# Layer-norm decoder block: quantised product, int4 SiLU FFN, grouped attention, routed experts

A Trainium2 kernel in raw Bass, and a series of changes to it. Each change is traced through the code, then its result is given.

The kernel runs a whole block on one core with hand-placed semaphores: sync loads data, gpsimd scales and normalises, scalar evaluates activations and cuts 16-bit high halves, vector computes statistics and low halves, and tensor multiplies. The context and the projection and expert weights arrive as 32 items through the two slots of `ring`; `ring_in`, `cut_hi` and `cut_lo` order load, high cut, low cut and the reuse of a slot, which after items 4 and 5 waits on `q2_ready` instead. The matrix products printed here are formed by `three` as high-high, high-low and low-high matmuls into a PSUM bank. The FFN walks HT = 11 hidden tiles with buffers chosen by `par`, and attention walks 8 * G = 128 score tiles through four rows of `xn`. In attention, `scored`, `masked`, `exped`, `inverted`, `p_ready`, `p_turned`, `p_hi`, `p_lo` and `pv_done` carry each tile from engine to engine.

## The inputs

The reference program's inputs, by name, type and shape:

~~~text
x: float32 [2, 256, 512]
ctx_4096: float32 [2, 512, 512]
mask_1x1xSxS2_ff0: float32 [1, 1, 256, 512]
L0_xattn_x1_scale: float32 [1]
L0_xattn_x1_zp: float32 [1]
L0_xattn_x2_scale: float32 [1]
L0_xattn_x2_zp: float32 [1]
L0_ffn_w1: int32 [5504, 64]
L0_ffn_s1: float32 [11008]
L0_ffn_w2: int32 [5504, 64]
L0_ffn_s2: float32 [11008]
L0_ffn_w3: int32 [5504, 64]
L0_ffn_s3: float32 [11008]
L1_xattn_q_proj_w: float32 [4096, 512]
L1_xattn_k_proj_w: float32 [1024, 512]
L1_xattn_v_proj_w: float32 [1024, 512]
L1_xattn_o_proj_w: float32 [512, 4096]
L1_xattn_q_norm_w: float32 [128]
L1_xattn_k_norm_w: float32 [128]
L1_ffn_gate_w: float32 [8, 512]
L1_ffn_gate_b: float32 [8]
L1_ffn_expert_w: float32 [8, 512, 512]
L1_ffn_expert_b: float32 [8, 512]
~~~

## The kernel

This version passes the check below. Parts that the changes do not touch are left out, as marked.

~~~python
from contextlib import ExitStack
import concourse.bass as bass
from concourse import mybir
ALU = mybir.AluOpType
ACT = mybir.ActivationFunctionType
AX = mybir.AxisListType
F32 = mybir.dt.float32
F16 = mybir.dt.float16
BF16 = mybir.dt.bfloat16
I32 = mybir.dt.int32
P = 128
B, S, S2, D = 2, 256, 512, 512
T = B * S // P
C = D // P
KT = S2 // P
HEADS, KV, HD = 32, 8, 128
REP = HEADS // KV
G = KV * B
QT = S // P
GROUP = 64
HIDDEN = 1376
HT = -(-HIDDEN // P)
EXPERTS = 8
EPS = 1e-5
W_SCALE = 64.0
P_SCALE = 1024.0
O_SCALE = 16.0
ROUND = 12582912.0
MID = 128.0
BIG = 3.0e38
CTX_T, WK, NAT, WV, WQ, WO, WE = [0, 2], [1, 3], [4, 5], [6, 7], 8, 16, 24
ITEMS = 32
ITEM = 2048
CUT_V, CUT_Q, CUT_O, CUT_E = 4, 6, 14, 22
FFN_INT, FFN_SC = 1024, 1536
def kernel_program(nc, x_in, stream, ffn_int, ffn_scale, mask_in, small_in, shift_in, ident_in, bias_in, out):
    with ExitStack() as ctx:
        def sem(name):
            return ctx.enter_context(nc.semaphore(name))
        arena = ctx.enter_context(nc.sbuf_tensor("arena", [P, 204 * 256], F32))
        def at(kib, n, dtype):
            words = n if dtype in (F32, I32) else n // 2
            a = arena[:, kib * 256:kib * 256 + words]
            return a if dtype == F32 else a.bitcast(dtype)
# ... lines 45 to 90 left out
        def sb(name, shape, dtype):
            return ctx.enter_context(nc.sbuf_tensor(name, shape, dtype))
# ... lines 93 to 119 left out
        bank = [ctx.enter_context(nc.psum_tensor(f"bank{i}", [P, 512], F32)) for i in range(8)]
# ... lines 121 to 159 left out
        v_cut_lo = sem("v_cut_lo")
        nibbles = sem("nibbles")
        floated = sem("floated")
        w_scaled = sem("w_scaled")
        w13_cut_hi = sem("w13_cut_hi")
        w13_cut_lo = sem("w13_cut_lo")
        w2_cut_hi = sem("w2_cut_hi")
        w2_cut_lo = sem("w2_cut_lo")
        ab_done = sem("ab_done")
        exp_a = sem("exp_a")
        silu_step = sem("silu_step")
        h_ready = sem("h_ready")
        h_cut_hi = sem("h_cut_hi")
        h_cut_lo = sem("h_cut_lo")
        ffn_tile = sem("ffn_tile")
        ffn_out = sem("ffn_out")
        scored = sem("scored")
        masked = sem("masked")
        exped = sem("exped")
        inverted = sem("inverted")
# ... lines 180 to 196 left out
        def wait(eng, s, count):
            if not (isinstance(count, int) and count <= 0):
                eng.wait_ge(s, count)
        def item_of(cut):
            return cut if cut < CUT_V else cut + 2
        def chunks(a):
            return a.rearrange("p (c n) -> p c n", c=C)
        def cut_target(cut, par):
            if cut in (0, 2):
                b = cut // 2
                return cT_hi[:, :, b * S2:(b + 1) * S2], cT_lo[:, :, b * S2:(b + 1) * S2]
            if cut in (1, 3):
                return chunks(wk_hi[:, cut // 2, :]), chunks(wk_lo[:, cut // 2, :])
            return chunks(wv_hi[:, cut - CUT_V, :]), chunks(wv_lo[:, cut - CUT_V, :])
        def k_units(eng, step, after_first=None, after_third=None):
            for half in range(2):
                step(half, 0, 0)
# ... lines 214 to 228 left out
        def _(sp):
            sp.dma_start(x_res, x_in.rearrange("(t p) d -> p t d", p=P)).then_inc(x_loaded, 16)
            def load_item(r, slot, count):
                if isinstance(r, int) and r < 2:
                    pass
                elif isinstance(r, int) and r < 6:
                    sp.wait_ge(cut_lo, r - 1)
                elif isinstance(r, int) and r < 8:
                    sp.wait_ge(q2_ready, r - 5)
                else:
                    sp.wait_ge(cut_lo, count)
                sp.dma_start(ring[:, slot, :], stream[r]).then_inc(ring_in[slot], 16)
            def load_ffn(j, par):
                wait(sp, w_scaled, j - 1)
                sp.dma_start(raw_int[par], ffn_int[j]).then_inc(ffn_in[par], 16)
                sp.dma_start(raw_sc[par], ffn_scale[j]).then_inc(ffn_in[par], 16)
            load_item(0, 0, 0)
            load_item(1, 1, 0)
            sp.dma_start(small[:], small_in).then_inc(const_in, 16)
            sp.dma_start(shift[:], shift_in).then_inc(const_in, 16)
            sp.dma_start(ident[:], ident_in).then_inc(const_in, 16)
            load_item(2, 0, 0)
            load_item(3, 1, 0)
            load_ffn(0, 0)
            load_item(4, 0, 0)
            load_item(5, 1, 0)
            load_ffn(1, 1)
            load_item(6, 0, 0)
            load_item(7, 1, 0)
            load_item(8, 0, 5)
            load_item(9, 1, 6)
            with sp.Fori(1, HT // 2) as m:
                load_ffn(2 * m, 0)
                load_ffn(2 * m + 1, 1)
            load_ffn(HT - 1, 0)
            sp.wait_ge(w_scaled, HT - 1)
            sp.dma_start(mask, mask_in.rearrange("(q p) n -> p q n", p=P)).then_inc(mask_loaded, 16)
            with sp.Fori(5, WE // 2) as m:
                load_item(2 * m, 0, 2 * m - 3)
                load_item(2 * m + 1, 1, 2 * m - 2)
            sp.wait_ge(scored, 8 * G)
            sp.dma_start(bias_f, bias_in).then_inc(bias_loaded, 16)
            with sp.Fori(WE // 2, ITEMS // 2) as m:
                load_item(2 * m, 0, 2 * m - 3)
                load_item(2 * m + 1, 1, 2 * m - 2)
            for t in range(T):
                sp.wait_ge(e_added, T * (EXPERTS - 1) + t + 1)
                sp.dma_start(out[t * P:(t + 1) * P, :], x_res[:, t, :]).then_inc(out_stored, 16)
            sp.wait_ge(out_stored, 16 * T)
        @block.gpsimd
        def _(pool):
            steps = [0]
            def then(ins):
                steps[0] += 1
                ins.then_inc(pool_step, 1)
                pool.wait_ge(pool_step, steps[0])
            pool.wait_ge(cst_ready, 1)
            pool.wait_ge(ln_rstd, 1)
            for t in range(T):
                then(nc.gpsimd.tensor_scalar(xn[:, t, :], x_res[:, t, :], ln_mv[:, t, 0:1], ln_r[:, t:t + 1],
                                             ALU.subtract, ALU.mult))
                then(nc.gpsimd.tensor_scalar(xn[:, t, :], xn[:, t, :], cst[:, 0:1], small[:, 1:2],
                                             ALU.mult, ALU.add))
                nc.gpsimd.tensor_scalar(xn[:, t, :], xn[:, t, :], 255.0, 0.0, ALU.min, ALU.max).then_inc(x_scaled, 1)
            for b in range(B):
                pool.wait_ge(ring_in[NAT[b] % 2], 16 * (NAT[b] // 2 + 1))
                raw = ring[:, NAT[b] % 2, :]
                then(nc.gpsimd.tensor_scalar(raw, raw, cst[:, 1:2], small[:, 3:4], ALU.mult, ALU.add))
                nc.gpsimd.tensor_scalar(raw, raw, 255.0, 0.0, ALU.min, ALU.max).then_inc(nat_scaled, 1)
            def scale_weights(j, par):
                pool.wait_ge(floated, j + 1)
                pool.wait_ge(ffn_in[par], 16 * (j + 2 - par))
                nc.gpsimd.tensor_tensor(w13_f, w13_f, raw_sc[par][:, 0:1024], ALU.mult)
                nc.gpsimd.tensor_tensor(w2_f[par], w2_f[par], raw_sc[par][:, 1024:1536],
                                        ALU.mult).then_inc(w_scaled, 1)
            scale_weights(0, 0)
            scale_weights(1, 1)
            with pool.Fori(1, HT // 2) as m:
                scale_weights(2 * m, 0)
                scale_weights(2 * m + 1, 1)
            scale_weights(HT - 1, 0)
            def normalise(k, u):
                pool.wait_ge(inverted, k + 1)
                nc.gpsimd.tensor_tensor(xn[:, u % 4, :], xn[:, u % 4, :],
                                        inv_p[:, u % 4:u % 4 + 1].broadcast_to([P, S2]),
                                        ALU.mult).then_inc(p_ready, 1)
            with pool.Fori(0, G) as g:
                for u in range(8):
                    normalise(8 * g + u, u)
        @block.scalar
        def _(act):
            def cut(c, par, target, scale):
                r = item_of(c) if isinstance(c, int) else c + 2
                act.wait_ge(ring_in[par], (r // 2 + 1) * 16 if isinstance(r, int) else 8 * (r - par) + 16)
                nc.scalar.activation(target, chunks(ring[:, par, :]), ACT.Copy, scale=scale).then_inc(cut_hi, 1)
            def layer_norm_std(stage, t0, t1):
                act.wait_ge(ln_stats, T * stage + t1)
                nc.scalar.activation(ln_sd[:, t0:t1], ln_mv[:, t0:t1, 1], ACT.Sqrt, bias=eps[:]).then_inc(ln_std, 1)
            def turned_x(stage):
                for t in range(T):
                    act.wait_ge(xT_turned, T * (stage - 1) + t + 1)
                    nc.scalar.activation(xT_hi[:, :, t * P:(t + 1) * P],
                                         bank[4 + t][:].rearrange("p (c n) -> p c n", c=C),
                                         ACT.Copy).then_inc(xT_cut_hi, 1)
            def norm_square(n, par, square):
                act.wait_ge(n_proj, n + 1)
                wait(act, n_sumsq, n - 1)
                nc.scalar.activation(square[:, par, :], bank[par][:], ACT.Square,
                                     scale=1.0 / W_SCALE).then_inc(n_square, 1)
                act.wait_ge(n_sumsq, n + 1)
                nc.scalar.activation(rms[:, par, :], sumsq[:, par, :], ACT.Sqrt, bias=eps[:],
                                     scale=1.0 / HD).then_inc(n_rms, 1)
            def norm_hi(n, par, target, weight):
                act.wait_ge(n_turned, n + 1)
                nc.scalar.activation(target, bank[2 + par][:].rearrange("p (h n) -> p h n", h=REP), ACT.Copy,
                                     scale=weight).then_inc(n_hi, 1)
            act.wait_ge(cst_ready, 1)
            layer_norm_std(0, 0, T)
            cut(0, 0, cut_target(0, 0)[0], 1.0)
            cut(1, 1, cut_target(1, 1)[0], W_SCALE)
            def k_tail(half, i, par):
                norm_hi(8 * half + i, par, kT_hi[:, REP * half:REP * half + REP, bass.ds(i * P, P)], cst[:, 11:12])
            def k_step(half, i, par):
                norm_square(8 * half + i, par, k_square)
                if isinstance(i, int) and i == 0:
                    if half:
                        k_tail(half - 1, 7, 1)
                else:
                    k_tail(half, i - 1, 1 - par)
# ... lines 358 to 363 left out
            act.wait_ge(const_in, 48)
            nc.scalar.activation(gate_hi[:], small[:, 24:56], ACT.Copy, scale=W_SCALE).then_inc(cst_ready, 1)
            for t in range(T):
                layer_norm_std(1, t, t + 1)
            def v_step(half, i, par):
                act.wait_ge(v_proj, 8 * half + i + 1)
                nc.scalar.activation(v_hi[:, REP * half:REP * half + REP, bass.ds(i * P, P)],
                                     bank[par][:].rearrange("p (h n) -> p h n", h=REP), ACT.Copy,
                                     scale=1.0 / W_SCALE).then_inc(v_cut_hi, 1)
            def to_float(j, par):
                act.wait_ge(nibbles, j + 1)
                wait(act, w13_cut_lo, j)
                nc.scalar.activation(w13_f, nib[:, 0:1024], ACT.Copy)
                wait(act, w2_cut_lo, j - 1)
                nc.scalar.activation(w2_f[par], nib[:, 1024:1536], ACT.Copy).then_inc(floated, 1)
            def w13_hi_part(j, par):
                act.wait_ge(w_scaled, j + 1)
                wait(act, ab_done, j - 1)
                nc.scalar.activation(w13_hi[par], w13_f, ACT.Copy, scale=W_SCALE).then_inc(w13_cut_hi, 1)
            def w2_hi_part(j, par):
                act.wait_ge(w_scaled, j + 1)
                wait(act, ffn_tile, j - 1)
                nc.scalar.activation(w2_hi[par], w2_f[par], ACT.Copy, scale=W_SCALE).then_inc(w2_cut_hi, 1)
            with act.Fori(0, 4) as m:
                v_step(0, 2 * m, 0)
# ... lines 389 to 395 left out
            w2_hi_part(0, 0)
            v_step(1, 6, 0)
            to_float(1, 1)
            v_step(1, 7, 1)
            w13_hi_part(1, 1)
            def ffn_step(j, par):
                if not (isinstance(j, int) and j + 2 >= HT):
                    to_float(j + 2, par)
                act.wait_ge(ab_done, j + 1)
                wait(act, h_ready, j)
                nc.scalar.activation(xn[:, 0, :], bank[2 * par][:], ACT.Exp, scale=-1.0 / W_SCALE).then_inc(exp_a, 1)
                act.wait_ge(h_ready, j + 1)
                wait(act, ffn_tile, j - 1)
                nc.scalar.activation(h_hi[par], xn[:, 3, :], ACT.Copy).then_inc(h_cut_hi, 1)
                if not (isinstance(j, int) and j + 2 >= HT):
                    w13_hi_part(j + 2, par)
                if not (isinstance(j, int) and j + 1 >= HT):
                    w2_hi_part(j + 1, 1 - par)
            ffn_step(0, 0)
            ffn_step(1, 1)
            with act.Fori(1, 4) as m:
                ffn_step(2 * m, 0)
                ffn_step(2 * m + 1, 1)
            for j in range(8, HT):
                ffn_step(j, j % 2)
            def q_cut(kv, par):
                wait(act, n_proj, 16 + 4 * kv - 4)
                cut(CUT_Q + kv, par, chunks(wq_hi[par]), W_SCALE)
            def q_target(flat, kv, t):
                base = kv * (B * REP * S) + (t // QT) * (REP * S)
                return flat[:, bass.ds(base, REP * S)].rearrange("p (h n) -> p h n", h=REP)[
                    :, :, (t % QT) * P:(t % QT + 1) * P]
            def q_tail(kv, t):
                norm_hi(16 + 4 * kv + t, t % 2, q_target(q_hi, kv, t), cst[:, 10:11])
            def q_group(kv, par):
                for t in range(T):
                    norm_square(16 + 4 * kv + t, t % 2, xn[:, 2:4, :])
                    if t:
                        q_tail(kv, t - 1)
                    elif not (isinstance(kv, int) and kv == 0):
                        q_tail(kv - 1, T - 1)
                    if t == 1 and not (isinstance(kv, int) and kv + 1 >= KV):
                        q_cut(kv + 1, 1 - par)
# ... lines 439 to 449 left out
            q_tail(7, T - 1)
            def o_hi_part(m, pair):
                act.wait_ge(pv_done, m + 1)
                nc.scalar.activation(q_hi[:, bass.ds(m * 512, 512)], bank[6 + pair][:], ACT.Copy,
                                     scale=O_SCALE / P_SCALE).then_inc(o_hi, 1)
            def attend(g, u):
                k = 8 * g + u
                first, last = isinstance(g, int) and g == 0, isinstance(g, int) and g == G
                if u == 0 and not (isinstance(g, int) and g < 2):
                    o_hi_part(2 * g - 3, 1)
                if u == 4 and not first:
                    o_hi_part(2 * g - 2, 0)
                if not last:
                    act.wait_ge(masked, k + 1)
                    nc.scalar.activation(xn[:, u % 4, :], xn[:, u % 4, :], ACT.Exp, bias=nmax[:, u % 4:u % 4 + 1],
                                         scale=-1.0, accum_out=psum_p[:, u % 4:u % 4 + 1]).then_inc(exped, 1)
                if not (first and u < 3) and not (last and u >= 3):
                    w = (u + 5) % 8
                    act.wait_ge(p_turned, k - 2)
                    if u >= 3:
                        wait(act, pv_done, 2 * g + w // 4 - 1)
                    else:
                        wait(act, pv_done, 2 * g - 2)
                    pair, h, qt = w // 4, w // 2 % 2, w % 2
                    nc.scalar.activation(pT_hi[pair][:, :, h * S + qt * P:h * S + (qt + 1) * P],
                                         bank[4 + w % 2][:].rearrange("p (k n) -> p k n", k=KT),
                                         ACT.Copy, scale=P_SCALE).then_inc(p_hi, 1)
            for u in range(8):
                attend(0, u)
            for u in range(8):
                attend(1, u)
            with act.Fori(2, G) as g:
                for u in range(8):
                    attend(g, u)
            for u in range(8):
                attend(G, u)
            o_hi_part(2 * G - 1, 1)
            def o_cut(kv, par):
                wait(act, o_group, kv - 1)
                cut(CUT_O + kv, par, chunks(wo_hi[par]), W_SCALE)
            def e_cut(j, par):
                wait(act, e_unit, T * (j - 1))
                cut(CUT_E + j, par, chunks(wq_hi[par]), W_SCALE)
# ... lines 493 to 506 left out
        def _(dve):
            steps = [0]
            def then(ins):
                steps[0] += 1
                ins.then_inc(dve_step, 1)
                dve.wait_ge(dve_step, steps[0])
            def cut(c, par, hi, lo, scale):
                dve.wait_ge(cut_hi, c + 1)
                nc.vector.scalar_tensor_tensor(lo, chunks(ring[:, par, :]), scale, hi, ALU.mult,
                                               ALU.subtract).then_inc(cut_lo, 1)
            def cut_k(c):
                hi, lo = cut_target(c, 0)
                cut(c, item_of(c) % 2, hi, lo, 1.0 if c in (0, 2) else W_SCALE)
            def layer_norm_stats(t):
                then(nc.vector.bn_stats(ln_st[:, t, :], x_res[:, t, :]))
                nc.vector.bn_aggr(ln_mv[:, t, :], ln_st[:, t, :]).then_inc(ln_stats, 1)
            def layer_norm_out(stage, t):
                dve.wait_ge(ln_std, 1 + T * (stage - 1) + t + 1)
                then(nc.vector.reciprocal(ln_r[:, t:t + 1], ln_sd[:, t:t + 1]))
                nc.vector.tensor_scalar(xn[:, t, :], x_res[:, t, :], ln_mv[:, t, 0:1], ln_r[:, t:t + 1],
                                        ALU.subtract, ALU.mult).then_inc(xn_ready, 1)
            def turned_x(stage):
                for t in range(T):
                    dve.wait_ge(xT_cut_hi, T * (stage - 1) + t + 1)
                    nc.vector.tensor_tensor(xT_lo[:, :, t * P:(t + 1) * P],
                                            bank[4 + t][:].rearrange("p (c n) -> p c n", c=C),
                                            xT_hi[:, :, t * P:(t + 1) * P], ALU.subtract).then_inc(xT_cut_lo, 1)
            def norm_scale(n, par, square, unit):
                dve.wait_ge(n_square, n + 1)
                nc.vector.tensor_reduce(sumsq[:, par, :], square[:, par, :].rearrange("p (h n) -> p h n", h=REP),
                                        AX.X, ALU.add).then_inc(n_sumsq, 1)
                dve.wait_ge(n_rms, n + 1)
                nc.vector.reciprocal(inv_rms[:, par, :], rms[:, par, :]).then_inc(n_inv, 1)
                dve.wait_ge(n_inv, n + 1)
                wait(dve, n_turned, n - 1)
# ... lines 542 to 546 left out
            def norm_lo(n, par, hi, lo, weight):
                dve.wait_ge(n_hi, n + 1)
                nc.vector.scalar_tensor_tensor(lo, bank[2 + par][:].rearrange("p (h n) -> p h n", h=REP), weight,
                                               hi, ALU.mult, ALU.subtract).then_inc(n_lo, 1)
            nc.vector.memset(ones_b[:], 1.0)
            nc.vector.memset(eps[:], EPS)
# ... lines 553 to 558 left out
            then(nc.vector.tensor_scalar(cst[:, 4:5], small[:, 3:4], -1.0, MID, ALU.mult, ALU.add))
            then(nc.vector.tensor_tensor(cst[:, 5:6], cst[:, 3:4], cst[:, 4:5], ALU.mult))
            then(nc.vector.tensor_scalar(cst[:, 5:6], cst[:, 5:6], float(S2), None, ALU.mult))
            nc.vector.tensor_scalar(cst[:, 10:12], small[:, 4:6], float(HD) ** -0.25, None,
                                    ALU.mult).then_inc(cst_ready, 1)
            dve.wait_ge(x_loaded, 16)
            for t in range(T):
                layer_norm_stats(t)
            dve.wait_ge(ln_std, 1)
            nc.vector.reciprocal(ln_r[:], ln_sd[:]).then_inc(ln_rstd, 1)
            cut_k(0)
            cut_k(1)
            def k_tail(half, i, par):
                hs = slice(REP * half, REP * half + REP)
                norm_lo(8 * half + i, par, kT_hi[:, hs, bass.ds(i * P, P)], kT_lo[:, hs, bass.ds(i * P, P)],
                        cst[:, 11:12])
            def k_step(half, i, par):
                norm_scale(8 * half + i, par, k_square, k_unit)
                if isinstance(i, int) and i == 0:
# ... lines 578 to 582 left out
            def quantise():
                for t in range(T):
                    dve.wait_ge(x_scaled, t + 1)
                    then(nc.vector.tensor_scalar(q1[:, t, :], xn[:, t, :], ROUND, ROUND + MID, ALU.add,
                                                 ALU.subtract))
                    nc.vector.tensor_reduce(row_sum[:, t:t + 1], q1[:, t, :], AX.X, ALU.add).then_inc(q1_ready, 1)
                for b in range(B):
                    dve.wait_ge(nat_scaled, b + 1)
                    nc.vector.tensor_scalar(q2[:, b, :, :], chunks(ring[:, NAT[b] % 2, :]), ROUND, ROUND + MID,
                                            ALU.add, ALU.subtract).then_inc(q2_ready, 1)
            k_units(dve, k_step, lambda: cut_k(2), lambda: cut_k(3))
            k_tail(1, 7, 1)
            for t in range(T):
                dve.wait_ge(q1_turned, t + 1)
                nc.vector.tensor_copy(q1T[:, :, t * P:(t + 1) * P],
                                      bank[4 + t % 2][:].bitcast(BF16)[:, 0:KT * P].rearrange(
                                          "p (k n) -> p k n", k=KT)).then_inc(q1T_ready, 1)
            cut_k(4)
            then(nc.vector.tensor_scalar(row_term[:], row_sum[:], cst[:, 4:5], cst[:, 5:6], ALU.mult, ALU.add))
# ... lines 602 to 618 left out
            def v_step(half, i, par):
                hs = slice(REP * half, REP * half + REP)
                dve.wait_ge(v_cut_hi, 8 * half + i + 1)
                nc.vector.scalar_tensor_tensor(v_lo[:, hs, bass.ds(i * P, P)],
                                               bank[par][:].rearrange("p (h n) -> p h n", h=REP), 1.0 / W_SCALE,
                                               v_hi[:, hs, bass.ds(i * P, P)], ALU.mult,
                                               ALU.subtract).then_inc(v_cut_lo, 1)
            def unpack(j, par):
                dve.wait_ge(ffn_in[par], 16 * (j + 2 - par))
                wait(dve, floated, j)
                words = raw_int[par][:, 0:512].rearrange("p (m h) -> p m h", m=4)
                out13 = nib[:, 0:1024].rearrange("p (m b h) -> p m b h", m=4, b=2)
                for b in range(2):
                    nc.vector.tensor_scalar(out13[:, :, b, :], words, shift[:, 4 + b:5 + b], 28,
                                            ALU.logical_shift_left, ALU.arith_shift_right)
                out2 = nib[:, 1024:1536].rearrange("p (q r) -> p q r", r=4)
                for r in range(4):
                    ins = nc.vector.tensor_scalar(out2[:, :, r], raw_int[par][:, 512 + 128 * r:640 + 128 * r],
                                                  shift[:, r:r + 1], 28, ALU.logical_shift_left,
                                                  ALU.arith_shift_right)
                ins.then_inc(nibbles, 1)
            def w13_lo_part(j, par):
                dve.wait_ge(w13_cut_hi, j + 1)
                nc.vector.scalar_tensor_tensor(w13_lo[par], w13_f, W_SCALE, w13_hi[par], ALU.mult,
                                               ALU.subtract).then_inc(w13_cut_lo, 1)
            def w2_lo_part(j, par):
                dve.wait_ge(w2_cut_hi, j + 1)
                nc.vector.scalar_tensor_tensor(w2_lo[par], w2_f[par], W_SCALE, w2_hi[par], ALU.mult,
                                               ALU.subtract).then_inc(w2_cut_lo, 1)
            with dve.Fori(0, 4) as m:
                v_step(0, 2 * m, 0)
# ... lines 650 to 655 left out
            w13_lo_part(0, 0)
            w2_lo_part(0, 0)
            unpack(1, 1)
            v_step(1, 6, 0)
            v_step(1, 7, 1)
            w13_lo_part(1, 1)
            def ffn_step(j, par):
                if not (isinstance(j, int) and j + 2 >= HT):
                    unpack(j + 2, par)
                dve.wait_ge(exp_a, j + 1)
                wait(dve, silu_step, 3 * j)
                nc.vector.tensor_scalar(xn[:, 0, :], xn[:, 0, :], 1.0, None, ALU.add).then_inc(silu_step, 1)
                dve.wait_ge(silu_step, 3 * j + 1)
                nc.vector.reciprocal(xn[:, 1, :], xn[:, 0, :]).then_inc(silu_step, 1)
                dve.wait_ge(silu_step, 3 * j + 2)
                nc.vector.tensor_tensor(xn[:, 2, :], bank[2 * par][:], xn[:, 1, :], ALU.mult).then_inc(silu_step, 1)
                dve.wait_ge(silu_step, 3 * j + 3)
                wait(dve, h_cut_lo, j)
                nc.vector.scalar_tensor_tensor(xn[:, 3, :], xn[:, 2, :], W_SCALE ** -2, bank[2 * par + 1][:],
                                               ALU.mult, ALU.mult).then_inc(h_ready, 1)
                dve.wait_ge(h_cut_hi, j + 1)
                nc.vector.tensor_tensor(h_lo[par], xn[:, 3, :], h_hi[par], ALU.subtract).then_inc(h_cut_lo, 1)
                if not (isinstance(j, int) and j + 2 >= HT):
                    w13_lo_part(j + 2, par)
                if not (isinstance(j, int) and j + 1 >= HT):
                    w2_lo_part(j + 1, 1 - par)
            ffn_step(0, 0)
            ffn_step(1, 1)
            with dve.Fori(1, 4) as m:
                ffn_step(2 * m, 0)
                ffn_step(2 * m + 1, 1)
            for j in range(8, HT):
                ffn_step(j, j % 2)
            def residual(stage, done, per, banks, scale):
                for t in range(T + 1):
                    if t < T:
# ... lines 692 to 698 left out
            def q_cut(kv, par):
                cut(CUT_Q + kv, par, chunks(wq_hi[par]), chunks(wq_lo[par]), W_SCALE)
            def q_target(flat, kv, t):
                base = kv * (B * REP * S) + (t // QT) * (REP * S)
                return flat[:, bass.ds(base, REP * S)].rearrange("p (h n) -> p h n", h=REP)[
                    :, :, (t % QT) * P:(t % QT + 1) * P]
            def q_tail(kv, t):
                norm_lo(16 + 4 * kv + t, t % 2, q_target(q_hi, kv, t), q_target(q_lo, kv, t), cst[:, 10:11])
            def q_group(kv, par):
                for t in range(T):
                    norm_scale(16 + 4 * kv + t, t % 2, xn[:, 2:4, :], xn[:, 0:2, :])
                    if t:
                        q_tail(kv, t - 1)
                    elif not (isinstance(kv, int) and kv == 0):
                        q_tail(kv - 1, T - 1)
                    if t == 1 and not (isinstance(kv, int) and kv + 1 >= KV):
                        q_cut(kv + 1, 1 - par)
            q_cut(0, 0)
            turned_x(2)
            q_group(0, 0)
            q_group(1, 1)
            with dve.Fori(1, 3) as m:
                q_group(2 * m, 0)
                q_group(2 * m + 1, 1)
            q_group(6, 0)
            q_group(7, 1)
            q_tail(7, T - 1)
            def o_lo_part(m, pair):
                dve.wait_ge(o_hi, m + 1)
                nc.vector.scalar_tensor_tensor(q_lo[:, bass.ds(m * 512, 512)], bank[6 + pair][:],
                                               O_SCALE / P_SCALE, q_hi[:, bass.ds(m * 512, 512)], ALU.mult,
                                               ALU.subtract).then_inc(o_lo, 1)
            def attend(g, u):
                k = 8 * g + u
                first, last = isinstance(g, int) and g == 0, isinstance(g, int) and g == G
                if u == 0 and not (isinstance(g, int) and g < 2):
                    o_lo_part(2 * g - 3, 1)
                if u == 4 and not first:
                    o_lo_part(2 * g - 2, 0)
                if not (first and u < 2) and not (last and u > 1):
                    wait(dve, exped, k - 1)
                if not last:
                    dve.wait_ge(scored, k + 1)
                    wait(dve, p_turned, k - 3)
                    if first and u == 0:
                        dve.wait_ge(mask_loaded, 16)
                if not (first and u < 2) and not (last and u > 1):
                    v = (u + 2) % 4
                    nc.vector.reciprocal(inv_p[:, v:v + 1], psum_p[:, v:v + 1]).then_inc(inverted, 1)
                if not last:
                    nc.vector.tensor_tensor_reduce(xn[:, u % 4, :], bank[u % 4][:], mask[:, u % 2, :], -1.0, BIG,
                                                   ALU.add, ALU.min, nmax[:, u % 4:u % 4 + 1]).then_inc(masked, 1)
                if not (first and u < 3) and not (last and u >= 3):
                    w = (u + 5) % 8
                    pair, h, qt = w // 4, w // 2 % 2, w % 2
                    dve.wait_ge(p_hi, k - 2)
                    cols = slice(h * S + qt * P, h * S + (qt + 1) * P)
                    nc.vector.scalar_tensor_tensor(pT_lo[pair][:, :, cols],
                                                   bank[4 + w % 2][:].rearrange("p (k n) -> p k n", k=KT), P_SCALE,
                                                   pT_hi[pair][:, :, cols], ALU.mult,
                                                   ALU.subtract).then_inc(p_lo, 1)
            for u in range(8):
                attend(0, u)
            for u in range(8):
                attend(1, u)
            with dve.Fori(2, G) as g:
                for u in range(8):
                    attend(g, u)
            for u in range(8):
                attend(G, u)
            o_lo_part(2 * G - 1, 1)
            def o_cut(kv, par):
                cut(CUT_O + kv, par, chunks(wo_hi[par]), chunks(wo_lo[par]), W_SCALE)
            def e_cut(j, par):
                cut(CUT_E + j, par, chunks(wq_hi[par]), chunks(wq_lo[par]), W_SCALE)
            with dve.Fori(0, KV // 2) as m:
                o_cut(2 * m, 0)
                o_cut(2 * m + 1, 1)
            e_cut(0, 0)
            e_cut(1, 1)
            dve.wait_ge(cst_ready, 2)
            then(nc.vector.scalar_tensor_tensor(gate_lo[:], small[:, 24:56], W_SCALE, gate_hi[:], ALU.mult,
                                                ALU.subtract))
            residual(3, o_out, 1, bank[0:4], 1.0 / (W_SCALE * O_SCALE))
            turned_x(3)
            gate_bias, index = small[:, 8:16], small[:, 16:24]
            for t in range(T):
                dve.wait_ge(logits, T)
                then(nc.vector.scalar_tensor_tensor(lg[:, t, :], bank[0][:, t * EXPERTS:(t + 1) * EXPERTS],
                                                    1.0 / W_SCALE, gate_bias, ALU.mult, ALU.add))
            then(nc.vector.tensor_reduce(top[:], lg[:], AX.X, ALU.max))
            for t in range(T):
                then(nc.vector.tensor_scalar(cand[:, t, :], lg[:, t, :], top[:, t:t + 1], float(EXPERTS),
                                             ALU.is_lt, ALU.mult))
                then(nc.vector.tensor_tensor(cand[:, t, :], cand[:, t, :], index, ALU.add))
            then(nc.vector.tensor_reduce(first[:], cand[:], AX.X, ALU.min))
            for t in range(T):
# ... lines 796 to 801 left out
            then(nc.vector.scalar_tensor_tensor(bias_hl[1], bias_f[:], W_SCALE, bias_hl[0], ALU.mult, ALU.subtract))
            dve.wait_ge(choice_turned, 1)
            nc.vector.tensor_copy(oneT, bank[1][0:EXPERTS, :].rearrange("e (t n) -> e t n", t=T)).then_inc(
                choice_T, 1)
            for t in range(T):
                dve.wait_ge(bias_out, t + 1)
                nc.vector.scalar_tensor_tensor(x_res[:, t, :], bank[2 + t % 2][:], 1.0 / W_SCALE,
                                               x_res[:, t, :], ALU.mult, ALU.add).then_inc(bias_added, 1)
            dve.wait_ge(bias_added, T)
            def expert(j):
                for t in range(T):
                    dve.wait_ge(e_unit, T * j + t + 1)
                    wait(dve, e_added, T * (j - 1) + t + 1)
                    nc.vector.scalar_tensor_tensor(x_res[:, t, :], bank[4 + t][:], onehot_s[:, t, bass.ds(j, 1)],
                                                   x_res[:, t, :], ALU.mult, ALU.add).then_inc(e_added, 1)
            expert(0)
            expert(1)
            with dve.Fori(1, EXPERTS // 2) as m:
                e_cut(2 * m, 0)
                expert(2 * m)
                e_cut(2 * m + 1, 1)
                expert(2 * m + 1)
        @block.tensor
        def _(pe):
            def three(out_ap, pairs, start=True, stop=True):
                n = 0
                for (w_hi, w_lo), (m_hi, m_lo) in pairs:
                    for w, m in ((w_hi, m_hi), (w_hi, m_lo), (w_lo, m_hi)):
                        mm = nc.tensor.matmul(out_ap, w, m, start=start and n == 0,
                                              stop=stop and n == 3 * len(pairs) - 1, skip_group_check=True)
                        n += 1
                return mm
            def turn_x(stage):
                for t in range(T):
                    pe.wait_ge(xn_ready, T * (stage - 1) + t + 1)
                    for c in range(C):
                        mm = nc.tensor.transpose(bank[4 + t][:, c * P:(c + 1) * P], xn[:, t, c * P:(c + 1) * P],
                                                 ident[:])
                    mm.then_inc(xT_turned, 1)
            def norm_turn(n, par, unit):
                pe.wait_ge(n_unit, n + 1)
# ... lines 843 to 847 left out
            def kv_project(i, par, half, w_hi, w_lo):
                tile = bass.ds(i * P, P)
                return three(bank[par][:], [((cT_hi[:, c, tile], cT_lo[:, c, tile]),
                                             (w_hi[:, half, c * 512:(c + 1) * 512],
                                              w_lo[:, half, c * 512:(c + 1) * 512])) for c in range(C)])
# ... lines 853 to 860 left out
            pe.wait_ge(const_in, 48)
            k_units(pe, k_step, None, lambda: pe.wait_ge(cut_lo, 3))
            norm_turn(15, 1, k_unit)
            for t in range(T):
# ... lines 865 to 883 left out
            def v_step(half, i, par):
                n = 8 * half + i
                wait(pe, v_cut_lo, n - 1)
                kv_project(i, par, half, wv_hi, wv_lo).then_inc(v_proj, 1)
# ... lines 888 to 934 left out
            def q_group(kv, par):
                pe.wait_ge(cut_lo, CUT_Q + kv + 1)
                for t in range(T):
                    n = 16 + 4 * kv + t
                    wait(pe, n_unit, n - 1)
                    tok = slice(t * P, (t + 1) * P)
                    three(bank[t % 2][:], [((xT_hi[:, c, tok], xT_lo[:, c, tok]),
                                            (wq_hi[par][:, c * 512:(c + 1) * 512],
                                             wq_lo[par][:, c * 512:(c + 1) * 512])) for c in range(C)]
                          ).then_inc(n_proj, 1)
                    if not (isinstance(n, int) and n == 16):
                        norm_turn(n - 1, 1 - t % 2, xn[:, 0:2, :])
# ... lines 947 to 953 left out
            def attend(g, u):
                k = 8 * g + u
                first, last = isinstance(g, int) and g == 0, isinstance(g, int) and g == G
                if not last:
                    wait(pe, masked, k - 3)
                    h, qt = u // 2, u % 2
                    off = g * (REP * S) + h * S + qt * P
                    three(bank[u % 4][:], [((q_hi[:, bass.ds(off, P)], q_lo[:, bass.ds(off, P)]),
                                            (kT_flat[0][:, bass.ds(g * S2, S2)],
                                             kT_flat[1][:, bass.ds(g * S2, S2)]))]).then_inc(scored, 1)
                if not (first and u < 3) and not (last and u >= 3):
                    w = (u + 5) % 8
                    pe.wait_ge(p_ready, k - 2)
                    wait(pe, p_lo, k - 4)
                    for c in range(KT):
                        mm = nc.tensor.transpose(bank[4 + w % 2][:, c * P:(c + 1) * P],
                                                 xn[:, w % 4, c * P:(c + 1) * P], ident[:])
                    mm.then_inc(p_turned, 1)
                if not first:
                    pair, c = u // 4, u % 4
                    if c == 0:
                        pe.wait_ge(p_lo, 8 * g - 4 if pair == 0 else 8 * g)
                        wait(pe, o_lo, 2 * g - 3 + pair)
                    off = (g - 1) * S2 + c * P
                    mm = three(bank[6 + pair][:], [((v_flat[0][:, bass.ds(off, P)], v_flat[1][:, bass.ds(off, P)]),
                                                    (pT_hi[pair][:, c, :], pT_lo[pair][:, c, :]))],
                               start=(c == 0), stop=(c == KT - 1))
                    if c == KT - 1:
                        mm.then_inc(pv_done, 1)
# ... lines 983 to 1021 left out
            def expert(j, par):
                pe.wait_ge(cut_lo, CUT_E + j + 1)
                for t in range(T):
                    wait(pe, e_added, T * (j - 1) + t + 1)
                    tok = slice(t * P, (t + 1) * P)
                    three(bank[4 + t][:], [((xT_hi[:, c, tok], xT_lo[:, c, tok]),
                                            (wq_hi[par][:, c * 512:(c + 1) * 512],
                                             wq_lo[par][:, c * 512:(c + 1) * 512])) for c in range(C)]
                          ).then_inc(e_unit, 1)
# ... lines 1031 to 1046 left out
def hidden_tiles(a):
    import numpy as np
    pad = np.zeros((HT * P - a.shape[0],) + a.shape[1:], a.dtype)
    return np.concatenate([a, pad]).reshape((HT, P) + a.shape[1:])
def kernel(**inputs):
# ... lines 1052 to 1058 left out
    def item(rows):
        return rows.reshape(C, P, 512).transpose(1, 0, 2).reshape(P, ITEM)
# ... lines 1061 to 1067 left out
    def words(w):
        w = w.reshape(HIDDEN, 2, 2, GROUP)
        return hidden_tiles(w).transpose(0, 3, 4, 2, 1).reshape(HT, P, 2 * P)
    def scales(s):
        s = s.reshape(HIDDEN, 2, 2, 2)
        s = np.repeat(hidden_tiles(s).transpose(0, 3, 2, 4, 1), GROUP, axis=1)
        return s.reshape(HT, P, 4 * P)
# ... lines 1075 to 1096 left out
    args = [nc.dram_tensor(f"in_{k}", v.shape, mb.dt.from_np(v.dtype), kind="ExternalInput").ap()
            for k, v in arrays.items()]
    out = nc.dram_tensor("out", (B * S, D), mb.dt.float32, kind="ExternalOutput").ap()
# ... lines 1100 to 1103 left out
~~~

## The check

Each version is built for the chip and then run in the instruction-level simulator with its race detector on. The run must end, and the outputs must be finite and agree with the reference within bounds. A version can fail by a data race (a PSUM bank conflict among them), a semaphore race, a deadlock, NaN or inf, wrong values, a read of memory that it has not written, or a refusal by the build. The simulator fills memory that was never written with NaN and refuses most reads of bytes that still belong to an earlier tile.

## Change 1, to the kernel above

~~~diff
--- before.py
+++ after.py
@@ -166,8 +166,7 @@
         w2_cut_hi = sem("w2_cut_hi")
         w2_cut_lo = sem("w2_cut_lo")
         ab_done = sem("ab_done")
-        exp_a = sem("exp_a")
-        silu_step = sem("silu_step")
+        silu_a = sem("silu_a")
         h_ready = sem("h_ready")
         h_cut_hi = sem("h_cut_hi")
         h_cut_lo = sem("h_cut_lo")
@@ -402,11 +401,11 @@
                 if not (isinstance(j, int) and j + 2 >= HT):
                     to_float(j + 2, par)
                 act.wait_ge(ab_done, j + 1)
-                wait(act, h_ready, j)
-                nc.scalar.activation(xn[:, 0, :], bank[2 * par][:], ACT.Exp, scale=-1.0 / W_SCALE).then_inc(exp_a, 1)
+                wait(act, h_ready, j - 1)
+                nc.scalar.activation(xn[:, par, :], bank[2 * par][:], ACT.Silu, scale=1.0 / W_SCALE).then_inc(silu_a, 1)
                 act.wait_ge(h_ready, j + 1)
                 wait(act, ffn_tile, j - 1)
-                nc.scalar.activation(h_hi[par], xn[:, 3, :], ACT.Copy).then_inc(h_cut_hi, 1)
+                nc.scalar.activation(h_hi[par], xn[:, 2 + par, :], ACT.Copy).then_inc(h_cut_hi, 1)
                 if not (isinstance(j, int) and j + 2 >= HT):
                     w13_hi_part(j + 2, par)
                 if not (isinstance(j, int) and j + 1 >= HT):
@@ -459,10 +458,6 @@
                     o_hi_part(2 * g - 3, 1)
                 if u == 4 and not first:
                     o_hi_part(2 * g - 2, 0)
-                if not last:
-                    act.wait_ge(masked, k + 1)
-                    nc.scalar.activation(xn[:, u % 4, :], xn[:, u % 4, :], ACT.Exp, bias=nmax[:, u % 4:u % 4 + 1],
-                                         scale=-1.0, accum_out=psum_p[:, u % 4:u % 4 + 1]).then_inc(exped, 1)
                 if not (first and u < 3) and not (last and u >= 3):
                     w = (u + 5) % 8
                     act.wait_ge(p_turned, k - 2)
@@ -474,6 +469,10 @@
                     nc.scalar.activation(pT_hi[pair][:, :, h * S + qt * P:h * S + (qt + 1) * P],
                                          bank[4 + w % 2][:].rearrange("p (k n) -> p k n", k=KT),
                                          ACT.Copy, scale=P_SCALE).then_inc(p_hi, 1)
+                if not last:
+                    act.wait_ge(masked, k + 1)
+                    nc.scalar.activation(xn[:, u % 4, :], xn[:, u % 4, :], ACT.Exp, bias=nmax[:, u % 4:u % 4 + 1],
+                                         scale=-1.0, accum_out=psum_p[:, u % 4:u % 4 + 1]).then_inc(exped, 1)
             for u in range(8):
                 attend(0, u)
             for u in range(8):
@@ -662,19 +661,12 @@
             def ffn_step(j, par):
                 if not (isinstance(j, int) and j + 2 >= HT):
                     unpack(j + 2, par)
-                dve.wait_ge(exp_a, j + 1)
-                wait(dve, silu_step, 3 * j)
-                nc.vector.tensor_scalar(xn[:, 0, :], xn[:, 0, :], 1.0, None, ALU.add).then_inc(silu_step, 1)
-                dve.wait_ge(silu_step, 3 * j + 1)
-                nc.vector.reciprocal(xn[:, 1, :], xn[:, 0, :]).then_inc(silu_step, 1)
-                dve.wait_ge(silu_step, 3 * j + 2)
-                nc.vector.tensor_tensor(xn[:, 2, :], bank[2 * par][:], xn[:, 1, :], ALU.mult).then_inc(silu_step, 1)
-                dve.wait_ge(silu_step, 3 * j + 3)
-                wait(dve, h_cut_lo, j)
-                nc.vector.scalar_tensor_tensor(xn[:, 3, :], xn[:, 2, :], W_SCALE ** -2, bank[2 * par + 1][:],
-                                               ALU.mult, ALU.mult).then_inc(h_ready, 1)
+                dve.wait_ge(silu_a, j + 1)
+                wait(dve, h_cut_lo, j - 1)
+                nc.vector.scalar_tensor_tensor(xn[:, 2 + par, :], xn[:, par, :], 1.0 / W_SCALE,
+                                               bank[2 * par + 1][:], ALU.mult, ALU.mult).then_inc(h_ready, 1)
                 dve.wait_ge(h_cut_hi, j + 1)
-                nc.vector.tensor_tensor(h_lo[par], xn[:, 3, :], h_hi[par], ALU.subtract).then_inc(h_cut_lo, 1)
+                nc.vector.tensor_tensor(h_lo[par], xn[:, 2 + par, :], h_hi[par], ALU.subtract).then_inc(h_cut_lo, 1)
                 if not (isinstance(j, int) and j + 2 >= HT):
                     w13_lo_part(j + 2, par)
                 if not (isinstance(j, int) and j + 1 >= HT):
@@ -808,19 +800,19 @@
                 nc.vector.scalar_tensor_tensor(x_res[:, t, :], bank[2 + t % 2][:], 1.0 / W_SCALE,
                                                x_res[:, t, :], ALU.mult, ALU.add).then_inc(bias_added, 1)
             dve.wait_ge(bias_added, T)
-            def expert(j):
+            def expert(j, following=None):
                 for t in range(T):
+                    if t == 1 and following is not None:
+                        e_cut(*following)
                     dve.wait_ge(e_unit, T * j + t + 1)
                     wait(dve, e_added, T * (j - 1) + t + 1)
                     nc.vector.scalar_tensor_tensor(x_res[:, t, :], bank[4 + t][:], onehot_s[:, t, bass.ds(j, 1)],
                                                    x_res[:, t, :], ALU.mult, ALU.add).then_inc(e_added, 1)
             expert(0)
-            expert(1)
             with dve.Fori(1, EXPERTS // 2) as m:
-                e_cut(2 * m, 0)
-                expert(2 * m)
-                e_cut(2 * m + 1, 1)
-                expert(2 * m + 1)
+                expert(2 * m - 1, (2 * m, 0))
+                expert(2 * m, (2 * m + 1, 1))
+            expert(EXPERTS - 1)
         @block.tensor
         def _(pe):
             def three(out_ap, pairs, start=True, stop=True):
~~~

The change computes SiLU with one Silu activation, double-buffers the FFN rows of xn by par, moves scalar's Exp behind the pT_hi cut in attend, and runs e_cut inside expert. Two things are to be checked: whether the h_ready and h_cut_lo waits at j - 1 protect each xn row until its last read, and whether scalar, vector, gpsimd and tensor always advance under the new attend order.

At step j scalar writes `xn[:, par, :]`. The last reader of that row is vector's product of step j - 2, which raises `h_ready` to j - 1, so `wait(act, h_ready, j - 1)` covers it. Vector writes `xn[:, 2 + par, :]`, read at step j - 2 by scalar's `h_hi` Copy and by vector's `h_lo` subtraction. The subtraction waits for `h_cut_hi` and raises `h_cut_lo` to j - 1, so `wait(dve, h_cut_lo, j - 1)` covers both readers.

In `attend`, scalar's cut at step k needs `p_turned` at k - 2. Tensor turns tile k - 3 once `p_ready`, and before it `inverted`, reach k - 2. Vector takes that reciprocal at step k - 1 on `exped` k - 2, which scalar's Exp of step k - 3 supplies.

The cut's `pv_done` count needs no more than tensor's step k, whose waits are `masked` k - 3, `p_ready` k - 2, `p_lo` k - 4 and, at u = 0 and u = 4, an `o_lo` count that vector raises at its step k - 4. Exp k then needs `masked` k + 1. Vector's step k asks first for `exped` k - 1, `scored` k + 1 and `p_turned` k - 3, at u = 0 and u = 4 also for an `o_hi` count that scalar raises at the start of its step k, and at the very first step for `mask_loaded`. None of these needs Exp k, so all four engines advance.

Verdict: it passes the check.

Result: the version passed the check.

## Change 2, to the kernel above

~~~diff
--- before.py
+++ after.py
@@ -723,6 +723,7 @@
             q_group(6, 0)
             q_group(7, 1)
             q_tail(7, T - 1)
+            dve.wait_ge(mask_loaded, 16)
             def o_lo_part(m, pair):
                 dve.wait_ge(o_hi, m + 1)
                 nc.vector.scalar_tensor_tensor(q_lo[:, bass.ds(m * 512, 512)], bank[6 + pair][:],
@@ -735,8 +736,6 @@
                     o_lo_part(2 * g - 3, 1)
                 if u == 4 and not first:
                     o_lo_part(2 * g - 2, 0)
-                if not (first and u < 2) and not (last and u > 1):
-                    wait(dve, exped, k - 1)
                 if not last:
                     dve.wait_ge(scored, k + 1)
                     wait(dve, p_turned, k - 3)
~~~

The change takes the exped wait out of vector's attend and adds a mask_loaded wait just before attention. Two things are to be checked: whether every reciprocal of psum_p, from the first tiles on, is ordered after the Exp that fills its column, and whether the added mask_loaded wait precedes every tensor_tensor_reduce that reads mask and can always be met.

In `attend(0, 2)` vector computes v = (2 + 2) % 4 = 0 and reads `psum_p[:, 0:1]`. Scalar's Exp of tile 0 writes that column through `accum_out` and signals `exped` alone. Two waits stand ahead of the reciprocal: `dve.wait_ge(scored, k + 1)`, here 3, and `wait(dve, p_turned, k - 3)`, whose count of -1 makes `wait` emit nothing.

`scored` comes from tensor, and at steps 0 to 2 its `wait(pe, masked, k - 3)` is empty too. Tensor therefore scores three tiles without hearing from scalar. Vector masks tiles 0 and 1 and then issues the reciprocal, while the Exp that `masked` 1 released can still be running. The read of the row sum has no order with its write, and `inv_p` can take a stale value.

The mask place holds. The wait stands after `q_tail(7, T - 1)`, ahead of every `attend`, hence of every reduction that reads `mask`. Sync issues the mask DMA at `w_scaled` HT - 1 = 10, and `scale_weights` supplies 11 increments without any wait on attention.

Verdict: it fails with a data race.

Result: the version failed with a data race.

~~~text
RaceCondition: Single-core race (core 0)
READ(psum_p) without proper synchronization with prior op WRITE(psum_p) which is Activation instruction #259, but this READ is only synchronized with Activation instructions through #258.
Prior Instruction I-982 : ACT Activation wait:S[masked]>=1 out=[dt.float32@arena_set+2048:[[52224, 128], [1, 512]], dt.float32@psum_p_set:[[4, 128], [1, 1]]] in=[dt.float32@arena_set+2048:[[52224, 128], [1, 512]], dt.float32@nmax_set:[[4, 128], [1, 1]], -1, 0] func=ActivationFunctionType.Exp  update:S[exped]++1
Current Instruction I-2277 : DVE Reciprocal wait:S[scored]>=3 out=[dt.float32@inv_p_set:[[4, 128], [1, 1]]] in=[dt.float32@psum_p_set:[[4, 128], [1, 1]]]  update:S[inverted]++1
~~~

## Change 3, to the kernel above

~~~diff
--- before.py
+++ after.py
@@ -263,14 +263,13 @@
             load_ffn(HT - 1, 0)
             sp.wait_ge(w_scaled, HT - 1)
             sp.dma_start(mask, mask_in.rearrange("(q p) n -> p q n", p=P)).then_inc(mask_loaded, 16)
-            with sp.Fori(5, WE // 2) as m:
+            with sp.Fori(5, ITEMS // 2 - 1) as m:
                 load_item(2 * m, 0, 2 * m - 3)
                 load_item(2 * m + 1, 1, 2 * m - 2)
             sp.wait_ge(scored, 8 * G)
             sp.dma_start(bias_f, bias_in).then_inc(bias_loaded, 16)
-            with sp.Fori(WE // 2, ITEMS // 2) as m:
-                load_item(2 * m, 0, 2 * m - 3)
-                load_item(2 * m + 1, 1, 2 * m - 2)
+            load_item(ITEMS - 2, 0, ITEMS - 5)
+            load_item(ITEMS - 1, 1, ITEMS - 4)
             for t in range(T):
                 sp.wait_ge(e_added, T * (EXPERTS - 1) + t + 1)
                 sp.dma_start(out[t * P:(t + 1) * P, :], x_res[:, t, :]).then_inc(out_stored, 16)
@@ -309,9 +308,9 @@
             scale_weights(HT - 1, 0)
             def normalise(k, u):
                 pool.wait_ge(inverted, k + 1)
-                nc.gpsimd.tensor_tensor(xn[:, u % 4, :], xn[:, u % 4, :],
-                                        inv_p[:, u % 4:u % 4 + 1].broadcast_to([P, S2]),
-                                        ALU.mult).then_inc(p_ready, 1)
+                pool.wait_ge(xT_turned, 2 * T)
+                nc.gpsimd.tensor_scalar(xn[:, u % 4, :], xn[:, u % 4, :], inv_p[:, u % 4:u % 4 + 1], P_SCALE,
+                                        ALU.mult, ALU.mult).then_inc(p_ready, 1)
             with pool.Fori(0, G) as g:
                 for u in range(8):
                     normalise(8 * g + u, u)
@@ -473,7 +472,7 @@
                     pair, h, qt = w // 4, w // 2 % 2, w % 2
                     nc.scalar.activation(pT_hi[pair][:, :, h * S + qt * P:h * S + (qt + 1) * P],
                                          bank[4 + w % 2][:].rearrange("p (k n) -> p k n", k=KT),
-                                         ACT.Copy, scale=P_SCALE).then_inc(p_hi, 1)
+                                         ACT.Copy).then_inc(p_hi, 1)
             for u in range(8):
                 attend(0, u)
             for u in range(8):
@@ -735,28 +734,24 @@
                     o_lo_part(2 * g - 3, 1)
                 if u == 4 and not first:
                     o_lo_part(2 * g - 2, 0)
-                if not (first and u < 2) and not (last and u > 1):
-                    wait(dve, exped, k - 1)
                 if not last:
                     dve.wait_ge(scored, k + 1)
                     wait(dve, p_turned, k - 3)
-                    if first and u == 0:
-                        dve.wait_ge(mask_loaded, 16)
-                if not (first and u < 2) and not (last and u > 1):
-                    v = (u + 2) % 4
-                    nc.vector.reciprocal(inv_p[:, v:v + 1], psum_p[:, v:v + 1]).then_inc(inverted, 1)
-                if not last:
+                    dve.wait_ge(mask_loaded, 16)
                     nc.vector.tensor_tensor_reduce(xn[:, u % 4, :], bank[u % 4][:], mask[:, u % 2, :], -1.0, BIG,
                                                    ALU.add, ALU.min, nmax[:, u % 4:u % 4 + 1]).then_inc(masked, 1)
+                if not (first and u == 0) and not (last and u > 0):
+                    dve.wait_ge(exped, k)
+                    v = (u + 3) % 4
+                    nc.vector.reciprocal(inv_p[:, v:v + 1], psum_p[:, v:v + 1]).then_inc(inverted, 1)
                 if not (first and u < 3) and not (last and u >= 3):
                     w = (u + 5) % 8
                     pair, h, qt = w // 4, w // 2 % 2, w % 2
                     dve.wait_ge(p_hi, k - 2)
                     cols = slice(h * S + qt * P, h * S + (qt + 1) * P)
-                    nc.vector.scalar_tensor_tensor(pT_lo[pair][:, :, cols],
-                                                   bank[4 + w % 2][:].rearrange("p (k n) -> p k n", k=KT), P_SCALE,
-                                                   pT_hi[pair][:, :, cols], ALU.mult,
-                                                   ALU.subtract).then_inc(p_lo, 1)
+                    nc.vector.tensor_tensor(pT_lo[pair][:, :, cols],
+                                            bank[4 + w % 2][:].rearrange("p (k n) -> p k n", k=KT),
+                                            pT_hi[pair][:, :, cols], ALU.subtract).then_inc(p_lo, 1)
             for u in range(8):
                 attend(0, u)
             for u in range(8):
@@ -783,7 +778,7 @@
             turned_x(3)
             gate_bias, index = small[:, 8:16], small[:, 16:24]
             for t in range(T):
-                dve.wait_ge(logits, T)
+                dve.wait_ge(logits, t + 1)
                 then(nc.vector.scalar_tensor_tensor(lg[:, t, :], bank[0][:, t * EXPERTS:(t + 1) * EXPERTS],
                                                     1.0 / W_SCALE, gate_bias, ALU.mult, ALU.add))
             then(nc.vector.tensor_reduce(top[:], lg[:], AX.X, ALU.max))
~~~

The change loads all but two ring items before bias_f, moves the P_SCALE factor into normalise, reorders vector's reciprocal in attend, and waits on logits per tile. Two things are to be checked: whether every cut_lo count that sync awaits before the bias_f load is reachable without bias_loaded, and whether each tile's columns of bank[0] may be read once logits reaches t + 1.

`sp.Fori(5, ITEMS // 2 - 1)` loads items 10 to 29 ahead of `bias_f`. Item 28 waits for `cut_lo` 25, which includes cut 24, `e_cut(2, 0)`. Vector issues that cut after `expert(1)`, which itself follows the `bias_hl[1]` line that reads `bias_f`. Sync thus stops at item 28 with `bias_f` unloaded: this count is not reachable, and here lies one fault.

Vector's logits loop stands ahead of that line. Of the expert cuts only `e_cut(0, 0)` and `e_cut(1, 1)` stand ahead of it, and their items 24 and 25 wait for counts 21 and 22, so it is met first. Tile t owns columns 8t to 8t + 7 of `bank[0]`, and all T = 4 tiles fill 32 columns of one 2 KiB bank. At t = 0 the wait is satisfied by `logits` 1, while tensor may still have tiles 1 to 3 to write there.

The Trainium skill's page on PSUM forbids two engines on one bank and quadrant at once, even on disjoint columns, and the hardware does not arbitrate. Nothing orders vector's read of tile 0 against tensor's matmuls for tile 1, so they can collide on a chip too.

Verdict: it fails with a data race.

Result: the version failed with a data race.

~~~text
PsumBankConflict: PSUM bank conflict (core 0): DVE READ(bank0) and the earlier PE WRITE(bank0) both use PSUM bank 0, partitions 0-31, and nothing orders them: the earlier instruction is PE instruction #3132 and engine DVE is only synchronized with PE instructions through #3120. Two engines may not access one 2048-byte PSUM bank within the same 32-partition quadrant at the same time, reads included and whether or not their bytes overlap (here partitions 0-127 on PE and 0-127 on DVE): the bank is one single-ported RAM per partition and the hardware does not arbitrate. On trn2 the NEFF runs to completion and NRT reports TRAINIUM_NC_ERROR_TYPE_PSUM_COLLISION (NRT_EXEC_COMPLETED_WITH_ERR, code 1004), a colliding read can return corrupted data and a colliding Activation or DVE write is mostly dropped; measured for every pairing of a PE write, an Activation read or write and a DVE read or write in one block, clean across quadrants and across banks. Order the two with a semaphore wait, or put them on different banks. (neuron-cc's scheduler fences such pairs, in a pass concourse does not run; Tile serializes the accesses to each PSUM bank.)
[cut]
~~~

## Change 4, on top of change 1

~~~diff
--- before.py
+++ after.py
@@ -564,7 +564,11 @@
             for t in range(T):
                 layer_norm_stats(t)
             dve.wait_ge(ln_std, 1)
-            nc.vector.reciprocal(ln_r[:], ln_sd[:]).then_inc(ln_rstd, 1)
+            then(nc.vector.reciprocal(ln_r[:], ln_sd[:]))
+            then(nc.vector.tensor_tensor(first[:], ln_r[:], ln_r[:], ALU.mult))
+            then(nc.vector.scalar_tensor_tensor(first[:], ln_mv[:, :, 1], eps[:], first[:], ALU.add, ALU.mult))
+            then(nc.vector.tensor_scalar(first[:], first[:], -0.5, 1.5, ALU.mult, ALU.add))
+            nc.vector.tensor_tensor(ln_r[:], ln_r[:], first[:], ALU.mult).then_inc(ln_rstd, 1)
             cut_k(0)
             cut_k(1)
             def k_tail(half, i, par):
@@ -727,19 +731,15 @@
                     o_lo_part(2 * g - 3, 1)
                 if u == 4 and not first:
                     o_lo_part(2 * g - 2, 0)
-                if not (first and u < 2) and not (last and u > 1):
-                    wait(dve, exped, k - 1)
                 if not last:
                     dve.wait_ge(scored, k + 1)
                     wait(dve, p_turned, k - 3)
-                    if first and u == 0:
-                        dve.wait_ge(mask_loaded, 16)
-                if not (first and u < 2) and not (last and u > 1):
-                    v = (u + 2) % 4
-                    nc.vector.reciprocal(inv_p[:, v:v + 1], psum_p[:, v:v + 1]).then_inc(inverted, 1)
-                if not last:
                     nc.vector.tensor_tensor_reduce(xn[:, u % 4, :], bank[u % 4][:], mask[:, u % 2, :], -1.0, BIG,
                                                    ALU.add, ALU.min, nmax[:, u % 4:u % 4 + 1]).then_inc(masked, 1)
+                if not (first and u == 0) and not (last and u > 0):
+                    dve.wait_ge(exped, k)
+                    v = (u + 3) % 4
+                    nc.vector.reciprocal(inv_p[:, v:v + 1], psum_p[:, v:v + 1]).then_inc(inverted, 1)
                 if not (first and u < 3) and not (last and u >= 3):
                     w = (u + 5) % 8
                     pair, h, qt = w // 4, w // 2 % 2, w % 2
~~~

The change adds a Newton step to the first ln_r using first as scratch, and in vector's attend drops the mask_loaded wait and moves the reciprocal behind the masked reduction. Two things are to be checked: whether the mask DMA has landed before the first tensor_tensor_reduce reads mask, and whether each reciprocal reads its psum_p column after the matching Exp without blocking scalar's attend.

Sync issues the mask DMA and then items 10 onwards. Mask and items have 128 partitions outermost (`item` ends in `reshape(P, ITEM)`), which the Trainium skill's DMA page spreads over k = 16 engines. That page states that an engine's semaphore increment lands after every earlier write from that engine. `ring_in[0]` at 96, item 10, therefore implies that the mask has landed. Scalar's cut 8 waits for that 96 and raises `cut_hi` to 9. Vector awaits 9 in the `q_cut(kv + 1, 1 - par)` of `q_group(1, 1)`, before any `attend`.

At step k vector masks tile k, awaits `exped` k, which covers tiles 0 to k - 1, and reads column (u + 3) % 4, that of tile k - 1. Exp k - 1 needs `masked` k from vector's step k - 1. It stands behind the cut of tile k - 4, whose `p_turned` k - 3 rests on a reciprocal of vector's step k - 3. The cut's `pv_done` needs tensor's step k - 1, with `p_lo` k - 5. All of these lie behind vector. Tile 127's reciprocal comes at step 128 on `exped` 128.

Verdict: it passes the check.

Result: the version passed the check.
